# A change to a kernel

A Trainium2 kernel in raw Bass. Each change is traced through the code before it is run; then its result is given, and at the end why.

## The inputs

From the reference program:

~~~python
kernel_name = 'mk_macaron_d2_jaxref_r4_e44e8f'
~~~

The reference program's inputs, by name, type and shape:

~~~text
L0_attn_x: float32 [2, 2048, 256]
L0_attn_Wq: float32 [256, 256]
L0_attn_Wk: float32 [256, 256]
L0_attn_Wv: float32 [256, 256]
L0_attn_Wff: float32 [256, 256]
L0_attn_bff: float32 [256]
L0_ffn_gate_w: float32 [6, 256]
L0_ffn_gate_b: float32 [6]
L0_ffn_ew1: float32 [6, 256, 256]
L0_ffn_ew2: float32 [6, 256, 256]
L0_ffn_ew3: float32 [6, 256, 256]
L0_ffn_fc1: float32 [256, 256]
L0_ffn_fc2: float32 [256, 256]
L0_ffn_fc3: float32 [256, 256]
L1_attn_w_q: float32 [256, 256]
L1_attn_w_k: float32 [256, 256]
L1_attn_w_v: float32 [256, 256]
L1_attn_w_o: float32 [256, 256]
L1_attn_rel_emb: float32 [65, 16]
L1_ffn_wf: float32 [256, 256]
L1_ffn_uf: float32 [256, 256]
L1_ffn_bf: float32 [256]
L1_ffn_wi: float32 [256, 256]
L1_ffn_ui: float32 [256, 256]
L1_ffn_bi: float32 [256]
L1_ffn_wc: float32 [256, 256]
L1_ffn_uc: float32 [256, 256]
L1_ffn_bc: float32 [256]
L1_ffn_wo: float32 [256, 256]
L1_ffn_uo: float32 [256, 256]
L1_ffn_bo: float32 [256]
L1_ffn_in_c: float32 [256]
~~~

## The kernel

This version passes the check below. Parts that the changes do not touch are left out, as marked.

~~~python
from contextlib import ExitStack
import numpy as np
import concourse.bass as bass
from concourse import mybir
ALU = mybir.AluOpType
ACT = mybir.ActivationFunctionType
F32 = mybir.dt.float32
BF16 = mybir.dt.bfloat16
AX_X = mybir.AxisListType.X
P = 128
D = 256
C = D // P
NB, S = 2, 2048
TOK = NB * S
TT = TOK // P
BLK = 512
TB = BLK // P
NBLK = TOK // BLK
TOP_K = 2
E = 6
H, DH = 16, 16
HC = P // DH
EPS = 1e-5
class Core:
# ... lines 25 to 31 left out
    def free_semaphores(self):
        nums = sorted(s.num for s in self.taken)
        first = [n for n in nums if n - 1 not in nums]
        after = [n + 1 for n in nums if n + 1 not in nums]
        with self.nc.Block() as block:
            @block.sync
            def _(sp):
                for lo, hi in zip(first, after):
                    sp.sem_clear(range(lo, hi))
# ... lines 41 to 43 left out
def alloc(nc, ctx, io):
# ... lines 45 to 51 left out
    k.xT = sb("xT", [P, 2, C, BLK])
# ... lines 53 to 56 left out
    k.psum = ctx.enter_context(nc.psum_tensor("psum", [P, 8, BLK], F32))
    return k
class LayerNorm:
# ... lines 60 to 66 left out
    def dve_stats(self, dve, n, half, g):
# ... lines 68 to 74 left out
        nc.vector.tensor_tensor(v[:, half, 0, :], st[:, :, 1], st[:, :, 4], ALU.add)
        nc.vector.tensor_tensor(v[:, half, 1, :], st[:, :, 1], st[:, :, 4], ALU.subtract)
        nc.vector.tensor_tensor(v[:, half, 2, :], st[:, :, 2], st[:, :, 5], ALU.add).then_inc(self.dve, 1)
        dve.wait_ge(self.dve, base + 2)
        nc.vector.tensor_scalar(v[:, half, 0, :], v[:, half, 0, :], 0.5, None, ALU.mult)
        nc.vector.scalar_tensor_tensor(v[:, half, 3, :], v[:, half, 1, :], 0.25, v[:, half, 1, :],
                                       ALU.mult, ALU.mult)
        nc.vector.tensor_scalar(v[:, half, 2, :], v[:, half, 2, :], 1.0 / D, EPS,
                                ALU.mult, ALU.add).then_inc(self.dve, 1)
        dve.wait_ge(self.dve, base + 3)
        nc.vector.tensor_tensor(v[:, half, 4, :], v[:, half, 2, :], v[:, half, 3, :],
                                ALU.add).then_inc(self.var, 1)
# ... lines 87 to 91 left out
    def dve_apply(self, dve, n, half, g):
        k, nc = self.k, self.k.nc
        dve.wait_ge(self.rstd, n + 1)
        for t in range(TB):
            last = nc.vector.tensor_scalar(k.xn[:, half, t, :], k.X[:, bass.ds(g + t, 1), :].rearrange("p a d -> p (a d)"),
                                           k.lnv[:, half, 0, t:t + 1], k.lnv[:, half, 5, t:t + 1],
                                           ALU.subtract, ALU.mult)
# ... lines 99 to 127 left out
def moe_stage(k, ctx, run):
    nc, io = k.nc, k.io
    sem = lambda name: k.semaphore(f"moe{run}_{name}")
    with ExitStack() as local:
# ... lines 132 to 136 left out
        ts = big[:, 1024:2048].rearrange("p (r n) -> p r n", r=2)
# ... lines 138 to 140 left out
        pT = sb("pT", [P, 2, BLK])
# ... lines 142 to 165 left out
        with nc.Block() as block:
# ... lines 167 to 179 left out
            def _(pe):
# ... lines 181 to 197 left out
                def up(n, half, e):
                    for m in range(C):
                        u = 2 * e + m
                        pe.wait_ge(h_ready, n * U + u + 1)
                        for kind in range(2):
                            for c in range(C):
                                last = nc.tensor.matmul(k.psum[:, 2 * (u % 2) + kind, :],
                                                        W[:, e, kind, c, m * P:(m + 1) * P],
# ... lines 206 to 239 left out
            def _(act):
                act.sem_inc(t_free, CREDIT)
                def misc(n, half, i):
                    act.wait_ge(t_ready, n * 4 + i + 1)
                    if i < 2:
                        ins = nc.scalar.copy(k.xT[:, half, i, :], k.psum[:, 6 + i, :])
                    elif i == 2:
                        ins = nc.scalar.activation(pT[0:E, half, :], k.psum[0:E, 6, :], ACT.Sigmoid, bias=gb[:, 0:1])
                    else:
                        ins = nc.scalar.copy(pr[:, half, :, :], k.psum[:, 7, :].rearrange("p (t n) -> p t n", t=TB)[:, :, 0:E])
# ... lines 250 to 263 left out
            def _(dve):
                dve.sem_inc(ts_ready, CREDIT)
                dve.sem_inc(h_ready, CREDIT)
                dve.sem_inc(x_upd, CREDIT)
                def gate(n, half):
# ... lines 269 to 277 left out
                    nc.vector.tensor_tensor(eq[:, half], eq[:, half], tie_b, ALU.mult).then_inc(g_dve, 1)
                    dve.wait_ge(g_dve, base + 2)
                    nc.vector.tensor_tensor(gt[:, half], gt[:, half], eq[:, half], ALU.add).then_inc(g_dve, 1)
                    dve.wait_ge(g_dve, base + 3)
                    nc.vector.reduce_sum(rank[:, half], gt[:, half], AX_X).then_inc(g_dve, 1)
                    dve.wait_ge(g_dve, base + 4)
                    nc.vector.scalar_tensor_tensor(wsel[:, half], rank[:, half], TOP_K - 0.5, p,
                                                   ALU.is_lt, ALU.mult).then_inc(g_dve, 1)
                    dve.wait_ge(g_dve, base + 5)
                    nc.vector.reduce_sum(tot[:, half], wsel[:, half], AX_X).then_inc(g_dve, 1)
                    dve.wait_ge(g_dve, base + 6)
                    nc.vector.tensor_scalar(tot[:, half], tot[:, half], 1e-8, None, ALU.add).then_inc(g_tot, 1)
# ... lines 290 to 292 left out
                    nc.vector.scalar_tensor_tensor(ge[:, half], wsel[:, half], 0.5,
                                                   tot[:, half].unsqueeze(2).to_broadcast([P, TB, E]),
                                                   ALU.mult, ALU.mult).then_inc(ge_ready, 1)
                def hidden(n, e):
                    for m in range(C):
                        u = 2 * e + m
                        dve.wait_ge(sg_ready, n * U + u + 1)
                        nc.vector.tensor_tensor(ts[:, u % 2, :], k.psum[:, 2 * (u % 2), :], sg[:, u % 2, :],
                                                ALU.mult).then_inc(ts_ready, 1)
                        dve.wait_ge(ts_ready, n * U + u + 1 + CREDIT)
                        nc.vector.tensor_tensor(h[:, e % 2, m, :], k.psum[:, 2 * (u % 2) + 1, :], ts[:, u % 2, :],
                                                ALU.mult).then_inc(h_ready, 1)
                def update(n, half, e):
                    for pair in range(2):
# ... lines 307 to 309 left out
                        for t2 in range(2):
# ... lines 311 to 313 left out
                            last = nc.vector.scalar_tensor_tensor(xt, k.psum[:, 4 + pair, t2 * D:(t2 + 1) * D], w, xt,
                                                                  ALU.mult, ALU.add)
# ... lines 316 to 335 left out
KT = S // P
QB = S // BLK
RANK = 3
REL = 32
BAND = REL + P
SKEW = BAND + 1
NEG = -1e18
GROUP = 4
ROW = 6 * DH
# ... lines 345 to 347 left out
MAX_BANKS = 1
MAX_SLOTS = 4
# ... lines 350 to 360 left out
def dram(k, name, shape, dt=F32):
    return k.nc.dram_tensor(name, shape, dt, kind="Internal").ap()
def alloc_attention(k, ctx):
    k.V = ctx.enter_context(k.nc.sbuf_tensor("values", [P, NB, H, KT, DH], F32))
# ... lines 365 to 368 left out
    k.TD = dram(k, "rel_scores", (NH, KT, P, REL))
    k.BB = dram(k, "bias_tiles", (4, KT * P * SKEW + SKEW))
    k.PB = dram(k, "band_probs", (NH * KT, P * SKEW + 4))
def qkv_stage(k, ctx, causal):
    nc, io = k.nc, k.io
    L = int(causal)
    sem = lambda name: k.semaphore(f"qkv{L}_{name}")
# ... lines 376 to 382 left out
    rr = take(2 * BLK).rearrange("p (r n) -> p r n", r=2)
    r1 = take(2 * BLK).rearrange("p (r n) -> p r n", r=2)
    parts = take(2 * RANK * BLK // 2).bitcast(BF16).rearrange("p (r t n) -> p r t n", r=2, t=RANK)
    if causal:
        cs = take(2 * S).rearrange("p (k n) -> p k n", k=2)
        ra = take(2 * BLK).rearrange("p (r n) -> p r n", r=2)
        rb = take(2 * BLK).rearrange("p (r n) -> p r n", r=2)
        relt = take(1 + REL)
# ... lines 391 to 393 left out
        dbig = take(HC * REL)
# ... lines 395 to 414 left out
    with nc.Block() as block:
        @block.sync
        def _(sp):
            name = f"attn{L}_w"
            sp.dma_start(big[:, 0:nw * C * D], io[name][:, :]).then_inc(s_w, 16)
            if causal:
# ... lines 421 to 423 left out
                row = io["rel"][0:1, :].rearrange("a d -> (a d)").unsqueeze(0).unsqueeze(0).to_broadcast([P, H, DH])
                sp.dma_start(rel0row.rearrange("p (h d) -> p h d", h=H), row).then_inc(s_w, 16)
            def store(n, u):
                kind, m, r = u // C, u % C, u % 2
                sp.wait_ge(p3_ready, n * NU + u + 1)
                dst = k.QD[kind][:, bass.ds(batch(n) * D + m * P, P), bass.ds(within(n) * BLK, BLK)]
# ... lines 430 to 435 left out
            for s in s_parts + s_t:
                sp.sem_inc(s, 16)
            if causal:
                for q in range(4):
                    tiles = k.BB[q, 0:KT * P * SKEW].rearrange("(t x) -> t x", t=KT)[:, 0:P * BAND]
                    src = io["bias0"][:, 0:BAND].unsqueeze(1).to_broadcast([P, KT, BAND])
# ... lines 442 to 454 left out
        def _(pool):
            pool.sem_inc(r1_ready, CREDIT)
# ... lines 457 to 468 left out
        def _(pe):
# ... lines 470 to 477 left out
            def unit(n, half, u):
                kind, m, r = u // C, u % C, u % 2
                pe.wait_ge(rr_ready, n * NU + u + 1)
                for s, which in enumerate((kind, 4 + kind) if causal else (kind,)):
# ... lines 482 to 494 left out
            def band(n, m, pair):
# ... lines 496 to 505 left out
            def blockwise(n, half, last):
# ... lines 507 to 511 left out
                if causal:
                    for m in range(C):
                        for pair in range(2):
                            band(n, m, pair)
# ... lines 516 to 522 left out
        def _(act):
            act.sem_inc(t_free, CREDIT)
            if not causal:
                act.sem_inc(rr_ready, CREDIT)
            def chunk(n, half, c):
                act.wait_ge(t_ready, n * C + c + 1)
                nc.scalar.copy(k.xT[:, half, c, :], k.psum[:, 6 + c, :]).then_inc(t_free, 1)
            for c in range(C):
                chunk(0, 0, c)
            def blockwise(n, half, last):
                for u in range(NU):
# ... lines 534 to 537 left out
                        nc.scalar.activation(rr[:, r, :], k.psum[:, 2 * r, :], ACT.Copy,
                                             scale=D ** -0.5 if u < C else 1.0).then_inc(rr_ready, 1)
                    act.wait_ge(rr_ready, n * NU + u + 1 + CREDIT)
                    act.wait_ge(s_parts[r], (n * 2 + u // 2 + 1) * 16)
                    nc.scalar.copy(parts[:, r, 0, :], rr[:, r, :]).then_inc(p1_ready, 1)
                    act.wait_ge(r1_ready, n * NU + u + 1 + CREDIT)
                    nc.scalar.copy(parts[:, r, 1, :], r1[:, r, :]).then_inc(p2_ready, 1)
                    if u >= 2 and not last:
                        chunk(n + 1, 1 - half, u - 2)
            looped(act, NBLK, blockwise)
        @block.vector
        def _(dve):
            dve.sem_inc(v_free, CREDIT)
            if causal:
                dve.sem_inc(rr_ready, CREDIT)
                dve.wait_ge(s_w, 16 * W_DMAS)
                nc.vector.tensor_scalar(rel, rel, rel0, None, ALU.subtract).then_inc(s_rel, 1)
                dve.wait_ge(s_rel, 1)
                nc.vector.tensor_tensor(dbig.rearrange("p (h j) -> p h j", h=HC),
                                        rel.unsqueeze(1).to_broadcast([P, HC, REL]),
                                        hmask.unsqueeze(2).to_broadcast([P, HC, REL]), ALU.mult).then_inc(s_rel, 1)
            ln.dve_stats(dve, 0, 0, 0)
            ln.dve_apply(dve, 0, 0, 0)
            def rotate(n, u):
                kind, r = u // C, u % 2
                cols = bass.ds(within(n) * BLK, BLK)
                scale = DH ** -0.5 if kind == 0 else 1.0
                dve.wait_ge(u_ready, n * NU + u + 1)
                dve.wait_ge(r1_ready, n * NU + u + 1)
                if u >= C:
                    dve.wait_ge(v_ready, n * NV + 2 + 2 * (u - C + 1))
                nc.vector.scalar_tensor_tensor(ra[:, r, :], k.psum[:, 2 * r, :], scale, cs[:, 0, cols],
                                               ALU.mult, ALU.mult)
                nc.vector.scalar_tensor_tensor(rb[:, r, :], k.psum[:, 2 * r + 1, :], scale, cs[:, 1, cols],
                                               ALU.mult, ALU.mult).then_inc(rot, 1)
                dve.wait_ge(rot, n * NU + u + 1)
                nc.vector.scalar_tensor_tensor(rr[:, r, :], ra[:, r, :], rel0 if kind else 0.0, rb[:, r, :],
                                               ALU.add, ALU.add).then_inc(rr_ready, 1)
            def values(n, pair):
                dve.wait_ge(v_ready, n * NV + pair + 1)
                src = k.psum[:, 4 + pair, :].rearrange("p (t h d) -> p t h d", t=2, h=H)
                for t2 in range(2):
                    dst = k.V[:, bass.ds(batch(n), 1), :, bass.ds(within(n) * TB + 2 * pair + t2, 1), :]
                    dst = dst.rearrange("p a h b d -> p (a h b) d")
                    if causal:
                        last = nc.vector.tensor_tensor(dst, src[:, t2], rel0row.rearrange("p (h d) -> p h d", h=H), ALU.add)
                    else:
                        last = nc.vector.tensor_copy(dst, src[:, t2])
                last.then_inc(v_free, 1)
            def band(n, m, pair):
                if pair == 0:
                    dve.wait_ge(s_t[m], (n * TB + 1) * 16)
                dve.wait_ge(v_ready, n * NV + 2 + 2 * m + pair + 1)
                nc.vector.tensor_copy(tsb[:, m, 2 * pair:2 * pair + 2, :],
                                      k.psum[:, 4 + pair, :].rearrange("p (t n) -> p t n", t=2)).then_inc(v_free, 1)
            def blockwise(n, half, last):
                if not last:
                    ln.dve_stats(dve, n + 1, 1 - half, (n + 1) * TB)
                if causal:
                    rotate(n, 0)
                    rotate(n, 1)
                for pair in range(2):
                    values(n, pair)
                if not last:
                    ln.dve_apply(dve, n + 1, 1 - half, (n + 1) * TB)
                if causal:
                    for m in range(C):
                        for pair in range(2):
                            band(n, m, pair)
                    rotate(n, 2)
                    rotate(n, 3)
            looped(dve, NBLK, blockwise)
def score_units(causal, kt):
    first = kt * P if causal else 0
    return [(j, max(first, j * BLK), (j + 1) * BLK) for j in range(QB) if (j + 1) * BLK > first]
def max_units(causal, t):
# ... lines 614 to 620 stand in the diff
        out += [(t, u) for u in max_units(causal, t)]
        if t % GROUP == 1 and t > 1:
            out.append((t, ("row", t // GROUP - 1, 0, 0)))
    out.append((KT - 1, ("row", KT // GROUP - 1, 0, 0)))
    return out
def tensor_order(causal, ring):
    fixed, late = 100, 100
    exp = lambda w: fixed + 0.75 * w
    reduce = lambda w: fixed / 2 + 1.04 * w
    cost = {"far": reduce, "band": lambda w: 4 * fixed + 2 * w, "row": lambda w: 4 * fixed}
    scores = [(kt, n, hi - lo) for kt in range(KT) for n, (_, lo, hi) in enumerate(score_units(causal, kt))]
    maxima = [(kind, hi - lo) for _, (kind, lo, hi, _) in ring[:-1]]
    order = [("score", 0, 0), ("last row", len(ring) - 1, 0)]
    pe = act = dve = 0.0
    exps, reduced, sums = [exp(BLK)], [], 0.0
    act, pe = exps[0], 500.0
    waiting = []
    exp_all, exp_done = sum(exp(w) for _, _, w in scores), exp(BLK)
    dve_all, dve_done = sum(cost[kind](w) for kind, w in maxima), 0.0
    u = 1
    while u < len(scores) or len(reduced) < len(maxima):
        m = len(reduced)
        s_start = m_start = float("inf")
        if u < len(scores):
            s_start = max(pe, exps[u - SCORE_BANKS] if u >= SCORE_BANKS else 0.0)
        if m < len(maxima):
            m_start = max(pe, reduced[m - MAX_SLOTS] if m >= MAX_SLOTS else 0.0)
            if maxima[m][0] == "row":
                m_start = max(m_start, sums)
        lead = exp_done / exp_all - dve_done / dve_all
        if s_start + LEAD_NS * lead < m_start or m == len(maxima):
            kt, n, w = scores[u]
            order.append(("score", kt, n))
            pe = s_start + 0.43 * w + fixed * causal
            act = max(act, pe + late) + exp(w)
            exps.append(act + late)
            exp_done += exp(w)
            if u + 1 == len(scores) or scores[u + 1][0] != kt:
                waiting.append((u + SCORE_BANKS, kt))
            if waiting and waiting[0][0] <= u:
                kt = waiting.pop(0)[1]
                order.append(("values", kt, 0))
                pe += 0.48 * sum(w for at, _, w in scores if at == kt)
            u += 1
        else:
            kind, w = maxima[m]
            order.append(("max", m, 0))
            pe = m_start + (0.43 * w if kind != "row" else 3 * fixed)
            dve = max(dve, pe + late) + cost[kind](w)
            reduced.append(dve + late)
            dve_done += cost[kind](w)
            if kind == "band":
                sums = dve + 4 * fixed
            m += 1
    return order + [("values", kt, 0) for _, kt in waiting]
def heads_stage(k, ctx, causal):
    nc, io = k.nc, k.io
    L = int(causal)
    sem = lambda name: k.semaphore(f"heads{L}_{name}")
    big = k.big
    at = [0]
    def take(n, dt=F32):
        at[0] += n
        v = big[:, at[0] - n:at[0]]
        return v.bitcast(dt) if dt != F32 else v
    MS = QB // MAX_BANKS + causal
    q_sb = take(4 * S // 2, BF16).rearrange("p (r n) -> p r n", r=4)
    k_sb = take(4 * S // 2, BF16).rearrange("p (r n) -> p r n", r=4)
    pT = take(4 * S).rearrange("p (r n) -> p r n", r=4)
    vh = take(2 * KT * VP).rearrange("p (r t d) -> p r t d", r=2, t=KT)
    osb = take(2 * BLK).rearrange("p (r n) -> p r n", r=2)
    mx = take(2 * KT * MS).rearrange("p (r t s) -> p r t s", r=2, t=KT)
    mm = take(2 * KT).rearrange("p (r t) -> p r t", r=2)
    nm = take(2 * KT // 2, BF16).rearrange("p (r t) -> p r t", r=2)
    identb = take(P // 2, BF16)
    if causal:
        bt = k.arena[:, 0:4 * KT * BAND].rearrange("p (r t c) -> p r t c", r=4, t=KT)
        sb = [buf[:, :, :, :].rearrange("p a b c -> p (a b c)")[:, 0:KT // 2 * BAND].rearrange("p (t c) -> p t c", c=BAND)
              for buf in (k.xn, k.xT)]
        band_group = lambda g: sb[g * GROUP // (KT // 2)][:, g * GROUP % (KT // 2):g * GROUP % (KT // 2) + GROUP, :]
        band_of = lambda t: sb[t // (KT // 2)][:, t % (KT // 2), :]
    SU = [score_units(causal, kt) for kt in range(KT)]
    S_BEFORE = [sum(len(x) for x in SU[:kt]) for kt in range(KT + 1)]
    NS = S_BEFORE[KT]
    RING = max_ring(causal)
    NM = len(RING)
    ORDER = tensor_order(causal, RING)
    ROWS_AT = [n for n, (_, u) in enumerate(RING) if u[0] == "row"]
    AFTER_ROW = [next((o[1:] for o in ORDER[ORDER.index(("max", n, 0)):] if o[0] == "score")) for n in ROWS_AT[:-1]]
# ... lines 710 to 716 stand in the diff
    skewed = [sem(f"skewed{q}") for q in range(4)]
    const = sem("const")
    s_ready = sem("s_ready")
    p_ready = sem("p_ready")
# ... lines 721 to 729 stand in the diff
    o_free = sem("o_free")
    o_stored = [sem(f"o_stored{r}") for r in range(2)]
    def band_cols(t):
        return (REL if t == 0 else 0), BAND
    with nc.Block() as block:
        @block.sync
        def _(sp):
            def load(i, q, turn):
                sp.wait_ge(pv_done, i * KT + KT)
                rows = bass.ds(i * DH, DH)
                at = 0
                for part, n in ((0, 3), (1, 2), (2, 1)):
                    for _ in range(n):
                        sp.dma_start(q_sb[at:at + DH, q, :], k.QD[0][part, rows, :]).then_inc(qk_loaded[q], 16)
                        at += DH
                at = 0
                for n in (3, 2, 1):
                    sp.dma_start(k_sb[at:at + n * DH, q, :], k.QD[1][0:n, rows, :]).then_inc(qk_loaded[q], 16)
                    at += n * DH
                if causal:
                    diag = k.BB[q, 1:1 + KT * P * SKEW].rearrange("(r c) -> r c", c=SKEW)[:, 0:REL]
                    src = k.TD[bass.ds(i, 1), :, :, :].rearrange("a t r j -> (a t r) j")
                    sp.dma_start(diag, src).then_inc(skewed[q], 16)
                    sp.wait_ge(skewed[q], 16 * (turn + 1))
                    slot = k.BB[q, 0:KT * P * SKEW].rearrange("(t x) -> t x", t=KT)[:, 0:P * BAND]
                    sp.dma_start(bt[:, q, :, :], slot.rearrange("t (r c) -> r t c", c=BAND)).then_inc(bt_loaded[q], 16)
            def store(j, r):
                sp.wait_ge(o_free, j + 2)
                for b in range(QB):
                    cols = slice(b * BLK, (b + 1) * BLK)
                    sp.dma_start(k.ND[bass.ds(j * DH, DH), cols], osb[32 * b:32 * b + DH, r, :]).then_inc(o_stored[r], 16)
                    sp.dma_start(k.DD[bass.ds(j, 1), cols], osb[32 * b + DH:32 * b + VW, r, :]).then_inc(o_stored[r], 16)
            for r in range(2):
                sp.sem_inc(o_stored[r], 16)
            for q in range(4):
                load(q, q, 0)
            with sp.Fori(1, NH // 4) as it:
                for q in range(4):
                    load(it * 4 + q, q, it)
                    store((it - 1) * 4 + q, q % 2)
            for q in range(4):
                store(NH - 4 + q, q % 2)
            for r in range(2):
                sp.wait_ge(o_stored[r], 16 * (1 + 2 * QB * NH // 2))
        @block.gpsimd
        def _(pool):
            def store_band(i, g):
                pool.wait_ge(pb_ready, i * NG + g + 1)
                dst = k.PB[bass.ds(i * KT + g * GROUP, GROUP), 0:P * BAND].rearrange("t (r c) -> r t c", c=BAND)
                pool.dma_start(dst, band_group(g)).then_inc(pb_stored[g], 16)
            def gather(i, q):
                pool.wait_ge(pv_done, PVC + (i - 1) * KT)
                src = k.V[:, bass.ds(i // H, 1), bass.ds(i % H, 1), :, :].rearrange("p a b t d -> p (a b t) d")
                nc.gpsimd.tensor_copy(vh[:, q % 2, :, 0:DH], src).then_inc(vh_ready, 1)
            pool.wait_ge(const, 1)
            if causal:
                for g in range(NG - 1):
                    store_band(0, g)
            def body(i, q, last):
                gather(i, q)
                if causal:
                    store_band(i, NG - 1)
                    if not last:
                        for g in range(NG - 1):
                            store_band(i + 1, g)
            heads_loop(pool, body)
            if causal:
                for g in range(NG):
                    pool.wait_ge(pb_stored[g], 16 * NH)
        @block.tensor
        def _(pe):
            def scores(i, q, kt, n):
                u = S_BEFORE[kt] + n
                j, lo, hi = SU[kt][n]
                bank = 4 + u % SCORE_BANKS
                if u >= SCORE_BANKS:
                    pe.wait_ge(p_ready, NS + i * NS + u + 1 - SCORE_BANKS)
                else:
# ... lines 808 to 814 stand in the diff
                    at = kt * P - lo
                    last = nc.tensor.matmul(k.psum[:, bank, at:at + P], bt[:, q, kt, REL:BAND], k.ident[:, :],
                                            start=False, stop=True, skip_group_check=True)
                if causal and lo <= (kt + 1) * P < hi:
                    at = (kt + 1) * P - lo
                    last = nc.tensor.matmul(k.psum[P - REL:P, bank, at:at + REL], bt[:, q, kt + 1, 0:REL],
                                            k.ident[:, 0:REL], start=False, stop=True, skip_group_check=True)
                last.then_inc(s_ready, 1)
            def weighted(i, q, kt):
                pe.wait_ge(p_ready, NS + i * NS + S_BEFORE[kt + 1])
                if kt == 0:
                    pe.wait_ge(vh_ready, i + 1)
                    pe.wait_ge(o_free, i + 1)
                for j, lo, hi in SU[kt]:
                    last = nc.tensor.matmul(k.psum[32 * j:32 * j + VP, 7, lo - j * BLK:hi - j * BLK],
                                            vh[:, q % 2, kt, :], pT[:, kt % 4, lo:hi],
                                            start=(kt == 0), stop=(kt == KT - 1), skip_group_check=True)
                last.then_inc(pv_done, 1)
# ... lines 833 to 839 stand in the diff
                        last = nc.tensor.matmul(k.psum[:, b + (c - lo) // BLK, 0:e - c],
                                                q_sb[0:ROW, q, t * P:(t + 1) * P], k_sb[0:ROW, q, c:e],
                                                start=True, stop=True)
                elif kind == "band":
                    c0, c1 = band_cols(t)
                    last = nc.tensor.matmul(k.psum[:, b, c0:c1], q_sb[0:ROW, q, t * P:(t + 1) * P],
                                            k_sb[0:ROW, q, lo + c0:hi], start=True, stop=True)
                else:
                    pe.wait_ge(nm_ready, i * NG + lo + 1)
                    for n in range(GROUP):
                        last = nc.tensor.matmul(k.psum[ROW:ROW + 1, b, n * P:(n + 1) * P],
                                                nm[:, q % 2, lo * GROUP + n:lo * GROUP + n + 1], identb[:, :],
                                                start=True, stop=True)
                last.then_inc(m_ready, 1)
            def arrived(i, q):
                pe.wait_ge(qk_loaded[q], 16 * LOADS * (i // 4 + 1))
                if causal:
                    pe.wait_ge(bt_loaded[q], 16 * (i // 4 + 1))
            pe.wait_ge(const, 3)
            arrived(0, 0)
            for idx in range(NM - 1):
                maxima(0, 0, idx)
            def body(i, q, last):
                if not last:
                    arrived(i + 1, (q + 1) % 4)
                for what, a, n in ORDER:
                    if what == "score":
                        scores(i, q, a, n)
                    elif what == "values":
                        weighted(i, q, a)
                    elif what == "last row":
                        maxima(i, q, a)
                    elif not last:
                        maxima(i + 1, (q + 1) % 4, a)
            heads_loop(pe, body)
        @block.scalar
        def _(act):
            act.sem_inc(p_ready, NS)
            def band_exp(i, q, g):
                act.wait_ge(nm_ready, i * NG + g + 1)
                for t in range(g * GROUP, (g + 1) * GROUP):
                    c0, c1 = band_cols(t)
                    last = nc.scalar.activation(band_of(t)[:, c0:c1], band_of(t)[:, c0:c1], ACT.Exp,
                                                bias=nm[:, q % 2, t:t + 1])
                last.then_inc(pb_ready, 1)
# ... lines 885 to 890 stand in the diff
                    for n, (j, lo, hi) in enumerate(SU[kt]):
                        u = S_BEFORE[kt] + n
# ... lines 893 to 907 stand in the diff
            nc.vector.memset(mx[:, :, :, :], -3e38)
            nc.vector.memset(k_sb[ROW:ROW + 1, :, :], 1.0).then_inc(const, 1)
            nc.vector.tensor_copy(identb, k.ident[:, :]).then_inc(const, 1)
            if causal:
                nc.vector.memset(band_of(0)[:, 0:REL], 0.0).then_inc(const, 1)
            dve.wait_ge(const, 3 + L)
# ... lines 914 to 947 stand in the diff
                dve.wait_ge(pv_done, PVC + (i + 1) * KT)
                dve.wait_ge(o_stored[q % 2], 16 * (1 + 2 * QB * (i // 2)))
                nc.vector.tensor_copy(osb[:, q % 2, :], k.psum[:, 7, :]).then_inc(o_free, 1)
            heads_loop(dve, body)
def project_stage(k, ctx, causal):
    nc, io = k.nc, k.io
    L = int(causal)
    sem = lambda name: k.semaphore(f"proj{L}_{name}")
    big = k.big
    at = [0]
    def take(n):
        at[0] += n
        return big[:, at[0] - n:at[0]]
    w = take(C * D).rearrange("p (c f) -> p c f", c=C)
    num = take(2 * C * BLK).rearrange("p (r c n) -> p r c n", r=2, c=C)
    rd = take(2 * C * BLK).rearrange("p (r c n) -> p r c n", r=2, c=C)
    o = take(2 * C * BLK).rearrange("p (r c n) -> p r c n", r=2, c=C)
    rec = take(BLK)
    bias = take(D)
    spread = take(P)
    if causal:
        wt = take(2 * H * REL).rearrange("p (r n) -> p r n", r=2)
        wT = take(H * REL // P * BLK).rearrange("p (g n) -> p g n", n=BLK)
        sm = take(C * BLK).rearrange("p (c n) -> p c n", c=C)
        rel = take(DH)
        rel0 = take(DH)
        jmask = take(GROUP)
        dbig = take(GROUP * DH)
    s_w, s_rec, s_rc = sem("weights"), sem("recip_dma"), sem("recip")
    s_ld = [sem(f"loaded{r}") for r in range(2)]
    s_wt = [sem(f"band_loaded{r}") for r in range(2)]
    rb_ready = sem("rb_ready")
    o_ready = sem("o_ready")
    y_ready = sem("y_ready")
    y_free = sem("y_free")
    s_b = sem("bias_added")
    tp_ready = sem("tp_ready")
    tp_free = sem("tp_free")
    ex_ready = sem("ex_ready")
    ex_done = sem("ex_done")
    s_rel = sem("rel")
    W_DMAS = 2 + (GROUP + 2 if causal else 1)
    NGR = H // GROUP
    with nc.Block() as block:
        @block.sync
        def _(sp):
            wv = io[f"attn{L}_w"].rearrange("p (k x) -> p k x", x=C * D)
            sp.dma_start(big[:, 0:C * D], wv[:, 3, :]).then_inc(s_w, 16)
            sp.dma_start(spread[0:HC, :], io["spread"][:, :]).then_inc(s_w, 16)
            if causal:
                for g in range(GROUP):
                    sp.dma_start(rel[g * REL:(g + 1) * REL, :], io["rel"][1:1 + REL, :]).then_inc(s_w, 16)
                sp.dma_start(rel0, io["rel"][0:1, :].to_broadcast([P, DH])).then_inc(s_w, 16)
                sp.dma_start(jmask, io["jmask"][:, :]).then_inc(s_w, 16)
            else:
                sp.dma_start(bias, io["bff"][0:1, :].to_broadcast([P, D])).then_inc(s_w, 16)
            sp.dma_start(rec, k.DD.rearrange("i (b c) -> (i b) c", b=QB)).then_inc(s_rec, 16)
            sp.wait_ge(s_rc, 1)
            sp.dma_start(k.RD.rearrange("i (b c) -> (i b) c", b=QB), rec).then_inc(s_rec, 16)
            sp.wait_ge(s_rec, 32)
            def load(n, half):
                sp.wait_ge(o_ready, (n + 1) * C)
                cols = bass.ds(within(n) * BLK, BLK)
                src = k.ND[bass.ds(batch(n) * D, D), cols]
                sp.dma_start(num[:, half, :, :], src.rearrange("(c p) n -> p c n", p=P)).then_inc(s_ld[half], 16)
                src = k.RD[bass.ds(batch(n) * H, H), cols]
                sp.dma_start(rd[0:HC, half, :, :], src.rearrange("(c h) n -> h c n", h=HC)).then_inc(s_ld[half], 16)
                if causal:
                    for t in range(TB):
                        sp.wait_ge(tp_ready, n * TB + t + 1)
                        tile = bass.DynSlice(batch(n) * H * KT + within(n) * TB + t, H, KT)
                        src = k.PB[tile, 1:1 + P * SKEW].rearrange("h (r c) -> r h c", c=SKEW)[:, :, 0:REL]
                        sp.dma_start(wt[:, t % 2, :].rearrange("p (h j) -> p h j", h=H), src).then_inc(s_wt[t % 2], 16)
            with sp.Fori(0, NBLK // 2) as it:
                for half in range(2):
                    load(it * 2 + half, half)
        @block.tensor
        def _(pe):
            pe.sem_inc(y_ready, 4)
            pe.wait_ge(s_w, 16 * W_DMAS)
            if causal:
                pe.sem_inc(ex_ready, C)
# ... lines 1030 to 1064 left out
        def _(act):
            if causal:
                act.sem_inc(tp_free, 2)
                def blockwise(n, half, last):
                    for t in range(TB):
                        act.wait_ge(tp_ready, 2 + n * TB + t + 1)
                        act.wait_ge(ex_ready, C + n * C)
                        nc.scalar.copy(wT[:, :, t * P:(t + 1) * P],
# ... lines 1073 to 1075 left out
        def _(dve):
            dve.sem_inc(o_ready, 2 * C)
            dve.sem_inc(y_free, 2)
# ... lines 1079 to 1081 left out
            if causal:
                dve.sem_inc(tp_ready, 2)
                nc.vector.tensor_tensor(rel, rel, rel0, ALU.subtract).then_inc(s_rel, 1)
                dve.wait_ge(s_rel, 1)
                nc.vector.tensor_tensor(dbig.rearrange("p (h d) -> p h d", h=GROUP),
                                        rel.unsqueeze(1).to_broadcast([P, GROUP, DH]),
                                        jmask.unsqueeze(2).to_broadcast([P, GROUP, DH]), ALU.mult).then_inc(s_rel, 1)
            def blockwise(n, half, last):
                dve.wait_ge(s_ld[half], 32 * (n // 2 + 1))
                for c in range(C):
                    src = num[:, half, c, :]
                    if causal:
                        dve.wait_ge(ex_ready, C + n * C + c + 1)
                        nc.vector.tensor_tensor(sm[:, c, :], k.psum[:, 2 + c, :], src, ALU.add).then_inc(ex_done, 1)
# ... lines 1096 to 1100 left out
                    nc.vector.tensor_tensor(o[:, half, c, :], k.psum[:, c, :], src, ALU.mult).then_inc(o_ready, 1)
                for pair in range(2):
                    tiles = k.X[:, bass.ds(n * TB + 2 * pair, 2), :]
                    if not causal:
                        nc.vector.tensor_tensor(tiles, tiles, bias.unsqueeze(1).to_broadcast([P, 2, D]),
                                                ALU.add).then_inc(s_b, 1)
                        dve.wait_ge(s_b, n * 2 + pair + 1)
                    dve.wait_ge(y_ready, 4 + n * 2 + pair + 1)
                    nc.vector.tensor_tensor(tiles, k.psum[:, 4 + pair, :].rearrange("p (t n) -> p t n", t=2), tiles,
                                            ALU.add).then_inc(y_free, 1)
            looped(dve, NBLK, blockwise)
def lstm_stage(k, ctx, run):
    nc, io = k.nc, k.io
    sem = lambda name: k.semaphore(f"lstm{run}_{name}")
# ... lines 1115 to 1120 left out
    xT = take(2 * 2 * C * BLK).rearrange("p (r t c n) -> p r t c n", r=2, t=2, c=C)
    gates = take(2 * 3 * C * BLK).rearrange("p (s g c n) -> p s g c n", s=2, g=3, c=C)
    ig = take(C * BLK).rearrange("p (c n) -> p c n", c=C)
    cell = take(2 * C * BLK).rearrange("p (s c n) -> p s c n", s=2, c=C)
    fc = take(C * BLK).rearrange("p (c n) -> p c n", c=C)
    pre = take(2 * BLK).rearrange("p (r n) -> p r n", r=2)
    th = take(2 * BLK).rearrange("p (r n) -> p r n", r=2)
# ... lines 1128 to 1130 left out
    NBK = S // BLK
# ... lines 1132 to 1145 left out
    with nc.Block() as block:
# ... lines 1147 to 1160 left out
        def _(pe):
# ... lines 1162 to 1180 left out
            def blockwise(n, r, last):
# ... lines 1182 to 1205 left out
                for i in range(NO):
# ... lines 1207 to 1210 left out
                    for t2 in range(2):
                        tile = slice((2 * pair + t2) * P, (2 * pair + t2 + 1) * P)
# ... lines 1213 to 1221 left out
        def _(act):
            act.sem_inc(t_free, 2)
            act.sem_inc(g_done, NU)
            def chunks(n, r):
                for i in range(NT):
                    act.wait_ge(t_ready, n * NT + i + 1)
                    nc.scalar.copy(xT[:, r, i // C, i % C, :], k.psum[:, 6 + i % C, :]).then_inc(t_free, 1)
# ... lines 1229 to 1247 left out
        def _(dve):
            dve.sem_inc(pre_done, 2)
            dve.sem_inc(x_done, 2)
# ... lines 1251 to 1258 left out
            nc.vector.tensor_tensor(b0, k.psum[:, 5, 0:NU].rearrange("p (g c) -> p g c", g=3), b[:, 0:3, :],
                                    ALU.add).then_inc(s_b0, 1)
            def state(n, s):
                base = n * 3 * C + (C if s else 0)
                for m in range(C):
                    dve.wait_ge(g_done, NU + n * 2 * NU + s * NU + 2 * C + m + 1)
                    nc.vector.tensor_tensor(ig[:, m, :], gates[:, s, 1, m, :], gates[:, s, 2, m, :],
                                            ALU.mult).then_inc(ig_done, 1)
                    if s:
                        nc.vector.tensor_tensor(fc[:, m, :], gates[:, s, 0, m, :], cell[:, 0, m, :],
                                                ALU.mult).then_inc(ig_done, 1)
                        dve.wait_ge(ig_done, base + 2 * m + 2)
                        nc.vector.tensor_tensor(cell[:, 1, m, :], fc[:, m, :], ig[:, m, :], ALU.add).then_inc(c_ready, 1)
                    else:
                        dve.wait_ge(ig_done, base + m + 1)
                        nc.vector.scalar_tensor_tensor(cell[:, 0, m, :], gates[:, s, 0, m, :], b[:, 3, m:m + 1],
                                                       ig[:, m, :], ALU.mult, ALU.add).then_inc(c_ready, 1)
            def update(n, i):
# ... lines 1277 to 1279 left out
                nc.vector.scalar_tensor_tensor(tiles, th[:, i % 2, :].rearrange("p (t n) -> p t n", t=2), 0.5, tiles,
                                               ALU.mult, ALU.add).then_inc(x_done, 1)
            def blockwise(n, r, last):
# ... lines 1283 to 1287 left out
                for i in range(NO):
                    dve.wait_ge(o_ready, n * NO + i + 1)
                    nc.vector.tensor_tensor(pre[:, i % 2, :].rearrange("p (t n) -> p t n", t=2),
                                            k.psum[:, 6 + i % 2, :].rearrange("p (t n) -> p t n", t=2),
                                            bo.unsqueeze(1).to_broadcast([P, 2, D]), ALU.add).then_inc(pre_done, 1)
# ... lines 1293 to 1327 left out
def _tables():
# ... lines 1329 to 1336 left out
    mask = np.where(c - REL > r, f(NEG), f(0)).astype(f)
    hm = (np.arange(P)[:, None] // DH == np.arange(HC)[None, :]).astype(f)
    spread = np.ascontiguousarray(hm.T)
    jm = (np.arange(P)[:, None] // REL == np.arange(GROUP)[None, :]).astype(f)
# ... lines 1341 to 1345 left out
def kernel(**inputs):
# ... lines 1347 to 1365 left out
    arrays["relT"] = _np.tile(a["L1_attn_rel_emb"][:1 + REL].T, (HC, 1))
# ... lines 1367 to 1375 left out
    for name, v in arrays.items():
        v = _np.ascontiguousarray(v)
        maps[f"in_{name}"] = v
        io[name] = nc.dram_tensor(f"in_{name}", v.shape, _mybir.dt.from_np(v.dtype), kind="ExternalInput").ap()
    io["out"] = nc.dram_tensor("out_0", (NB, S, D), _mybir.dt.float32, kind="ExternalOutput").ap()
# ... lines 1381 to 1383 left out
~~~

## The check

Each version is built for the chip and then run in the instruction-level simulator with its race detector on. The run must end, and the outputs must be finite and agree with the reference within bounds. A version can fail by a data race, a semaphore race, a deadlock, NaN or inf, wrong values, a read of memory that it has not written, or a refusal by the build. The simulator fills memory that was never written with NaN and refuses most reads of bytes that still belong to an earlier tile. The race detector takes semaphore waits and drains, with what follows from them, as order. Queue order serves between TensorE's matmuls and transposes, except in the row-tile case below; on another engine it does not order a compute instruction's write after an earlier compute instruction's read, whatever the distance. It also counts as data races, when nothing orders them, two engines on one PSUM bank and 32-partition quadrant, reads included; two matmuls from different row tiles of one tiling mode into one bank and quadrant; and two Pool instructions in which different Q7 cores both read or both write the same 16 partitions, the cores being counted from each operand's start partition. A wait on an engine's compute instruction covers its earlier compute instructions. Most reads of SBUF or PSUM bytes last written under another tensor's name are refused, padding included.

## Change 1, to the kernel above

~~~diff
--- before.py
+++ after.py
@@ -614,7 +614,7 @@
     wide = MAX_BANKS * BLK
     end = t * P - REL if causal else S
     far = [("far", lo, min(lo + wide, end), lo // wide) for lo in range(0, max(end, 0), wide)]
-    return far + [("band", t * P - REL, (t + 1) * P, QB // MAX_BANKS)] * causal
+    return [("band", t * P - REL, (t + 1) * P, QB // MAX_BANKS)] * causal + far
 def max_ring(causal):
     out = []
     for t in range(KT):
@@ -710,7 +710,8 @@
     LOADS = 6 + 3
     NG = KT // GROUP
     PVC = 4 * KT
-    MC = MAX_SLOTS
+    M_BEFORE = [sum(u[0] != "row" for _, u in RING[:n]) for n in range(NM + 1)]
+    NX = M_BEFORE[NM]
     assert NM % MAX_SLOTS == 0
     qk_loaded = [sem(f"qk_loaded{q}") for q in range(4)]
     bt_loaded = [sem(f"bt_loaded{q}") for q in range(4)]
@@ -721,9 +722,10 @@
     pv_done = sem("pv_done")
     m_ready = sem("m_ready")
     m_free = sem("m_free")
+    row_done = sem("row_done")
+    band_max = sem("band_max")
     mm_ready = sem("mm_ready")
     nm_ready = sem("nm_ready")
-    band_sum = sem("band_sum")
     pb_ready = sem("pb_ready")
     pb_stored = [sem(f"pb_stored{g}") for g in range(NG)]
     vh_ready = sem("vh_ready")
@@ -808,7 +810,7 @@
                     former = max(v for v in range(NS) if v % SCORE_BANKS == u)
                     pe.wait_ge(p_ready, i * NS + former + 1)
                 if kt == 0:
-                    pe.wait_ge(m_free, MC + i * NM + ROWS_AT[j] + 1)
+                    pe.wait_ge(row_done, NG + i * NG + j + 1)
                 last = nc.tensor.matmul(k.psum[:, bank, 0:hi - lo], k_sb[0:ROW + 1, q, kt * P:(kt + 1) * P],
                                         q_sb[0:ROW + 1, q, lo:hi], start=True, stop=not causal, skip_group_check=causal)
                 if causal and lo <= kt * P < hi:
@@ -833,7 +835,12 @@
             def maxima(i, q, idx):
                 t, (kind, lo, hi, slot) = RING[idx]
                 b = MAX_BANKS * (idx % MAX_SLOTS)
-                pe.wait_ge(m_free, i * NM + idx + 1)
+                former = idx - MAX_SLOTS if idx >= MAX_SLOTS else idx - MAX_SLOTS + NM
+                turn = NX if idx >= MAX_SLOTS else 0
+                if RING[former][1][0] == "row":
+                    pe.wait_ge(row_done, i * NG + (NG if turn else 0) + former + 1 - M_BEFORE[former])
+                else:
+                    pe.wait_ge(m_free, i * NX + turn + M_BEFORE[former] + 1)
                 if kind == "far":
                     for c in range(lo, hi, BLK):
                         e = min(c + BLK, hi)
@@ -885,6 +892,13 @@
             if causal:
                 for g in range(NG - 1):
                     band_exp(0, 0, g)
+            def row(i, q, g):
+                idx = ROWS_AT[g]
+                act.wait_ge(m_ready, i * NM + idx + 1)
+                nc.scalar.copy(q_sb[ROW:ROW + 1, q, g * BLK:(g + 1) * BLK],
+                               k.psum[ROW:ROW + 1, MAX_BANKS * (idx % MAX_SLOTS), :]).then_inc(row_done, 1)
+            for g in range(NG - 1):
+                row(0, 0, g)
             def body(i, q, last):
                 for kt in range(KT):
                     act.wait_ge(pv_done, PVC + i * KT + kt - 3)
@@ -893,15 +907,20 @@
                         act.wait_ge(s_ready, i * NS + u + 1)
                         nc.scalar.activation(pT[:, kt % 4, lo:hi], k.psum[:, 4 + u % SCORE_BANKS, 0:hi - lo],
                                              ACT.Exp).then_inc(p_ready, 1)
+                        if (kt, n) == (0, 0):
+                            row(i, q, NG - 1)
                         if causal and (kt, n) == (0, 2):
                             band_exp(i, q, NG - 1)
-                        if causal and not last and (kt, n) in AFTER_ROW:
-                            band_exp(i + 1, (q + 1) % 4, AFTER_ROW.index((kt, n)))
+                        if not last and (kt, n) in AFTER_ROW:
+                            row(i + 1, (q + 1) % 4, AFTER_ROW.index((kt, n)))
+                            if causal:
+                                band_exp(i + 1, (q + 1) % 4, AFTER_ROW.index((kt, n)))
             heads_loop(act, body)
         @block.vector
         def _(dve):
             dve.sem_inc(pv_done, PVC)
-            dve.sem_inc(m_free, MC)
+            dve.sem_inc(m_free, NX)
+            dve.sem_inc(row_done, NG)
             dve.sem_inc(o_free, 1)
             nc.vector.memset(vh[:, :, :, DH + 1:VP], 0.0)
             nc.vector.memset(vh[:, :, :, DH:DH + 1], 1.0).then_inc(const, 1)
@@ -914,34 +933,36 @@
             def maxima(i, q, idx, first=False):
                 t, (kind, lo, hi, slot) = RING[idx]
                 r, b = q % 2, MAX_BANKS * (idx % MAX_SLOTS)
+                if kind == "row":
+                    return
                 dve.wait_ge(m_ready, i * NM + idx + 1)
                 if kind == "far":
                     src = k.psum[:, b:b + MAX_BANKS, :].rearrange("p b n -> p (b n)")[:, 0:hi - lo]
                     nc.vector.reduce_max(mx[:, r, t, slot:slot + 1], src, AX_X).then_inc(m_free, 1)
-                elif kind == "band":
+                else:
                     c0, c1 = band_cols(t)
                     dve.wait_ge(bt_loaded[q], 16 * (i // 4 + 1))
                     if not first:
                         dve.wait_ge(pb_stored[t // GROUP], 16 * i)
                     nc.vector.tensor_tensor(band_of(t)[:, c0:c1], k.psum[:, b, c0:c1], bt[:, q, t, c0:c1],
-                                            ALU.add).then_inc(band_sum, 1)
-                    dve.wait_ge(band_sum, i * KT + t + 1)
-                    nc.vector.reduce_max(mx[:, r, t, slot:slot + 1], band_of(t)[:, c0:c1], AX_X).then_inc(m_free, 1)
-                else:
-                    nc.vector.tensor_copy(q_sb[ROW:ROW + 1, q, lo * BLK:(lo + 1) * BLK],
-                                          k.psum[ROW:ROW + 1, b, :]).then_inc(m_free, 1)
-                ends = idx + 1 == NM or RING[idx + 1][0] != t or RING[idx + 1][1][0] == "row"
-                if kind != "row" and ends and t % GROUP == GROUP - 1:
-                    g = t // GROUP
-                    ts = slice(g * GROUP, (g + 1) * GROUP)
-                    dve.wait_ge(m_free, MC + i * NM + idx + 1)
-                    nc.vector.reduce_max(mm[:, r, ts], mx[:, r, ts, :], AX_X).then_inc(mm_ready, 1)
-                    dve.wait_ge(mm_ready, i * NG + g + 1)
-                    nc.vector.tensor_scalar(nm[:, r, ts], mm[:, r, ts], -1.0, None, ALU.mult).then_inc(nm_ready, 1)
+                                            ALU.add).then_inc(m_free, 1)
+                if causal and (t == 0 or slot == 0):
+                    c0, c1 = band_cols(t)
+                    dve.wait_ge(m_free, NX + i * NX + M_BEFORE[idx] + (t == 0))
+                    nc.vector.reduce_max(mx[:, r, t, MS - 1:MS], band_of(t)[:, c0:c1], AX_X).then_inc(band_max, 1)
+                if RING[idx + 1][0] != t or RING[idx + 1][1][0] == "row":
+                    if t % GROUP == GROUP - 1:
+                        g = t // GROUP
+                        ts = slice(g * GROUP, (g + 1) * GROUP)
+                        dve.wait_ge(m_free, NX + i * NX + M_BEFORE[idx + 1])
+                        if causal:
+                            dve.wait_ge(band_max, i * KT + t + 1)
+                        nc.vector.reduce_max(mm[:, r, ts], mx[:, r, ts, :], AX_X).then_inc(mm_ready, 1)
+                        dve.wait_ge(mm_ready, i * NG + g + 1)
+                        nc.vector.tensor_scalar(nm[:, r, ts], mm[:, r, ts], -1.0, None, ALU.mult).then_inc(nm_ready, 1)
             for idx in range(NM - 1):
                 maxima(0, 0, idx, first=True)
             def body(i, q, last):
-                maxima(i, q, NM - 1)
                 if not last:
                     for idx in range(NM - 1):
                         maxima(i + 1, (q + 1) % 4, idx)
~~~

### Trace

1. The hunks in order.
- `max_units`: the band unit moves ahead of the far units; RING order changes.
- Constants: `MC` goes; `M_BEFORE` and `NX` (non-row unit counts) come.
- Semaphores: `row_done` and `band_max` come, `band_sum` goes.
- PE `scores`: the kt 0 wait moves from `m_free` to `row_done`.
- PE `maxima`: the wait for the former user of banks 0-3 splits into `row_done` or `m_free`.
- ACT: new `row` copies psum partition 96 to `q_sb[96]`. Three rows are issued before the loop and the others inside the body.
- DVE preamble: `m_free` starts at NX, `row_done` at NG.
- DVE `maxima`: rows return at once; the band add increments `m_free`; the band reduction comes later and increments `band_max`; the `maxima(i, q, NM - 1)` call is dropped.

2. The causal ring. `end = t*128 - 32` gives far counts 0 for t=0, 1 for t=1..4, 2 for t=5..8, 3 for t=9..12 and 4 for t=13..15, 36 in all. With 16 bands and 4 rows, NM = 56 and NX = 52; 56 % 4 = 0 holds.
- Indices: t0 is 0; t1 1-2; t2 3-4; t3 5-6; t4 7-8; t5 9-11; row 0 is 12; t6 13-15; t7 16-18; t8 19-21; t9 22-25; row 1 is 26.
- Row 2 is 44 and row 3 is 55. The band slot 4 equals `MS - 1` for MS = 5.

3. Do the split counts match? For idx 0, former is 52 and `M_BEFORE[52]` = 49, so the wait is `m_free >= 50`, met by the initial 52. For idx 3, former is 55, a row: 55 + 1 - 52 = 4, met by the initial NG = 4. For idx 16, former is 12: NG + 12 + 1 - 12 = 5, that is, row 0 of this head. For idx 30, former 26 gives 4 + 27 - 25 = 6; for idx 48, former 44 gives 4 + 45 - 42 = 7. For head 1, idx 3 asks for 8, the last row of head 0. The arithmetic names the right user each time.

4. Could the two incrementers of `row_done` race? DVE does `sem_inc(row_done, NG)` in its preamble. ACT's first row waits `m_ready >= 13`, and PE issues idx 12 only after `nm_ready >= 1`, which DVE raises later in its own queue. The DVE increment comes first through that chain, so this closes.

5. ACT's new write to `q_sb[96:97, q, ...]`. The source is fp32 in PSUM, the target bf16 in SBUF, one partition from 96; ScalarE may read PSUM, so it is legal. Row 96 is outside the DMA rows (6*16 = 96, partitions 0-95). Former readers are the scores of head i-4, whose `s_ready` ACT has already waited on. New readers at kt 0 wait `row_done >= NG + i*NG + j + 1`. Bytes and order hold.

6. Does the new ACT preamble make progress in the causal stage? ACT order:
- `for g in range(NG - 1): band_exp(0, 0, g)`, each beginning with `act.wait_ge(nm_ready, i * NG + g + 1)`;
- only after all three, `for g in range(NG - 1): row(0, 0, g)`.
So ACT needs `nm_ready` 1, 2 and 3 before it copies row 0.

7. Follow PE in its preamble, `for idx in range(NM - 1): maxima(0, 0, idx)`.
- idx 0-11 pass as DVE frees the banks. DVE finishes t=3 at idx 6 and raises `nm_ready` to 1.
- idx 12 (row 0, bank 0) waits `nm_ready >= 1` and goes; `m_ready` becomes 13.
- idx 13, 14 and 15 have formers 9, 10 and 11, all non-row, freed by DVE. `m_ready` becomes 16.
- idx 16 is the band of t=7, bank 0, former 12, a row: PE waits `row_done >= 5`. The value is 4.

8. Who can raise it? DVE now returns for rows: `if kind == "row": return`. The only other increment is ACT's copy `.then_inc(row_done, 1)`. ACT has passed band_exp(0,0,0) and stands at band_exp(0,0,1), waiting `nm_ready >= 2`.

9. Who raises `nm_ready` to 2? DVE, at the group end for t=7, idx 18, since `t % GROUP == GROUP - 1`. DVE first waits `m_ready >= 17` for idx 16, but `m_ready` is 16 because PE is held at idx 16. The cycle is complete: PE waits for ACT's row 0, ACT waits for DVE's second group, DVE waits for PE's idx 16. No timing avoids it: each queue is in program order and the waits are unconditional. Previously DVE copied the row itself, so PE did not depend on ACT here.

10. The non-causal stage: `band_exp` is under `if causal`, so ACT goes straight to the rows. Row 0 is idx 24, and idx 28 waits for it; ACT needs only `m_ready >= 25`. The preamble completes. In the body, `row(i + 1, ...)` follows the exponential of the next score after the row. Four maxima in the tensor order between a row and its next score would stall PE too; the exact order depends on `LEAD_NS`, whose line is left out, so no claim rests on it. DVE's `m_free` wait at a group end is NX + i*NX + `M_BEFORE[idx + 1]`, exactly its own increments.

11. The band reduction. For t=0 it waits NX + 0 + 1, the add just issued. For t=1, slot 0 is idx 2 with `M_BEFORE[2]` = 2, which covers the band at idx 1. It reads `band_of(t)` after that add. Before the group's max, `band_max >= i*KT + t + 1` is waited on, and ACT's in-place exponential follows `nm_ready`, so the reduction is done. In `RING[idx + 1]` the index stays below NM, since the last idx run is 54. No race here.

12. Weighing. Counts, bank hand-over and the SBUF hazards close. The certain fault is the three-way cycle in head 0 of the causal stage, at idx 16 with `row_done` stuck at 4. Nothing in the printed non-causal stage is certain to fail before it. The forecast is a deadlock.

Verdict before the run: it deadlocks (chance of passing: 3 in 100).

### Result

The version deadlocked.

~~~text
DeadlockException: Deadlock detected!
simulate(): machine quiescent with 36 timeline(s) still parked — deadlock:
  core 0 I-16084: parked on SemWait { wait: SyncWait { sync_type: semaphore, id: 109, ant_name: Some("heads1_pb_ready"), wait_mode: sem_ge_imm, wait_value: Some(2), wait_reg: None }, receive_overhead_ns: 8 }
  core 0 I-16432: parked on SemWait { wait: SyncWait { sync_type: semaphore, id: 105, ant_name: Some("heads1_row_done"), wait_mode: sem_ge_imm, wait_value: Some(5), wait_reg: None }, receive_overhead_ns: 29 }
  core 0 I-19735: parked on SemWait { wait: SyncWait { sync_type: semaphore, id: 108, ant_name: Some("heads1_nm_ready"), wait_mode: sem_ge_imm, wait_value: Some(2), wait_reg: None }, receive_overhead_ns: 8 }
[cut]
~~~

## Trying a fix

Steps 6 to 9 found this fault. The cut message shows PE at `heads1_row_done` 5 and two waits at 2, likely ACT on `heads1_nm_ready` and Pool on `heads1_pb_ready`. ACT must copy row 0 before it waits for the second group.

~~~diff
--- before.py
+++ after.py
@@ -890,7 +890,4 @@
                                                 bias=nm[:, q % 2, t:t + 1])
                 last.then_inc(pb_ready, 1)
-            if causal:
-                for g in range(NG - 1):
-                    band_exp(0, 0, g)
             def row(i, q, g):
                 idx = ROWS_AT[g]
@@ -900,4 +897,6 @@
             for g in range(NG - 1):
                 row(0, 0, g)
+                if causal:
+                    band_exp(0, 0, g)
             def body(i, q, last):
                 for kt in range(KT):
~~~

ACT now copies row 0 once `m_ready` is 13, which lets PE issue idx 16, and only then waits for later groups; rows 1 and 2 follow the same pattern. No count changes. The remaining risk is in the body, where a row copy follows the next score: four maxima between a row and that score would stall PE. The modelled DVE times make a score likely within that stretch, so a pass is expected. Chance of passing: 84 in 100.

The patched version passed the check.

The run confirms that the cycle is gone and that no second fault shows in the simulator; the patched version was not run on a chip. The patch cures the fault and keeps the whole change. It gives up only the place of the first `band_exp` calls ahead of the row copies. Placing `band_exp(0, 0, g)` just before `row(0, 0, g)` in one loop would also break the cycle. The forecast's "The modelled DVE times make a score likely" rests in part on the left-out `LEAD_NS` line, so it was a guess.

## Why change 1 failed

The deciding rule comes from the code: unconditional waits, each in its queue's program order, form a cycle that no timing can avoid. Before the change DVE copied each row itself, so the bank's release did not depend on ACT's place in its preamble. A chip would likely hang too (not run): the Trainium skill's page on debugging hangs names unsatisfiable semaphore waits as a cause.

The trace in hindsight. Steps 6 to 9 decided it, and they hold. Step 10 left the body's tensor order open because the `LEAD_NS` line is left out; the patched version keeps that order and those body hooks, and its pass settles that doubt for the simulator. The pass also agrees with the closures in steps 3, 4, 5 and 11.

To carry over. When a bank's release moves to another engine, list what that engine waits for earlier in its queue, preamble included, and test whether those waits need work that the producer can issue only after the bank is free. Here the reuse distance of `MAX_SLOTS` units set how far PE could run ahead.
